# A change to a kernel

A Trainium2 kernel in Tile for eight cores. Each change is traced through the code before it is run; then its result is given, and at the end why.

## The inputs

From the reference program:

~~~python
kernel_name = 'mk_seq_preln_d1_jaxref_r8_727b3c'
_drawn_inputs = setup_float32
def setup_float32(seed: int=0):
    np.random.seed(seed)
    _w = jnp.asarray
    def _L0_attn_setup():
        import jax, jax.numpy as jnp
        import numpy as np
        EMBED_DIM = 128
        NUM_HEADS = 16
        HEAD_DIM = EMBED_DIM // NUM_HEADS
        FEATURE_EPS = 1e-06
        DEN_EPS = 1e-06
        key = jax.random.key(0)
        k_x, k_qw, k_qb, k_ow, k_ob = jax.random.split(key, 5)
        b, l = (2, 256)
        x = jax.random.normal(k_x, (b, l, EMBED_DIM), dtype=jnp.float32)
        s = 1.0 / np.sqrt(EMBED_DIM)
        qkv_w = jax.random.uniform(k_qw, (3 * EMBED_DIM, EMBED_DIM), minval=-s, maxval=s, dtype=jnp.float32)
        qkv_b = jax.random.uniform(k_qb, (3 * EMBED_DIM,), minval=-s, maxval=s, dtype=jnp.float32)
        out_w = jax.random.uniform(k_ow, (EMBED_DIM, EMBED_DIM), minval=-s, maxval=s, dtype=jnp.float32)
        out_b = jax.random.uniform(k_ob, (EMBED_DIM,), minval=-s, maxval=s, dtype=jnp.float32)
        return {'x': x, 'qkv_w': qkv_w, 'qkv_b': qkv_b, 'out_w': out_w, 'out_b': out_b}
    _L0_attn_in = _L0_attn_setup()
    def _L0_ffn_setup():
        import jax, jax.numpy as jnp
        import numpy as np
        B, S, D, E, K = (4, 256, 128, 8, 2)
        H = 4 * D
        key = jax.random.key(0)
        k0, k1, k2, k3 = jax.random.split(key, 4)
        x = jax.random.normal(k0, (B, S, D), dtype=jnp.float32)
        router_w = jax.random.normal(k1, (E, D), dtype=jnp.float32) * 0.02
        w1 = jax.random.normal(k2, (E, H, D), dtype=jnp.float32) * 0.02
        w2 = jax.random.normal(k3, (E, D, H), dtype=jnp.float32) * 0.02
        return {'x': x, 'router_w': router_w, 'w1': w1, 'w2': w2}
    _L0_ffn_in = _L0_ffn_setup()
    _d = {'L0_attn_x': _L0_attn_in['x'], 'L0_attn_qkv_w': _L0_attn_in['qkv_w'], 'L0_attn_qkv_b': _L0_attn_in['qkv_b'], 'L0_attn_out_w': _L0_attn_in['out_w'], 'L0_attn_out_b': _L0_attn_in['out_b'], 'L0_ffn_router_w': _L0_ffn_in['router_w'], 'L0_ffn_w1': _L0_ffn_in['w1'], 'L0_ffn_w2': _L0_ffn_in['w2']}
    _x0 = _d['L0_attn_x']
    _d['L0_attn_x'] = jax.random.normal(jax.random.fold_in(jax.random.key(0), 1), (4, 512, 128), dtype=_x0.dtype)
    del _x0
    return _d
def setup_float32(seed=0):
    import zlib
    import numpy as np
    out = dict(_drawn_inputs(seed))
    spreads = {}
    factors = {'L0_ffn_router_w': 5.241, 'L0_ffn_w1': 4.622, 'L0_ffn_w2': 4.574}
    for name, (base, spread) in spreads.items():
        noise = np.random.default_rng([zlib.crc32(name.encode()), seed]).standard_normal(out[name].shape)
        drawn = base * np.exp(spread * noise) if base else spread * noise
        out[name] = jnp.asarray(drawn.astype(out[name].dtype))
    for name, factor in factors.items():
        out[name] = (out[name] * factor).astype(out[name].dtype)
    return out
def setup_inputs():
    return {k: jnp.asarray(v).astype(jnp.bfloat16) for k, v in setup_float32(0).items()}
~~~

## The kernel

This version passes the check below.

~~~python
import numpy as np
import ml_dtypes
from concourse import mybir, bass
from concourse.libnrt import (
    PhysicalAddress,
    get_dma_mask_from_physical,
    logical_to_physical_core_id,
    TRN2_NUM_CORES_PER_NODE as NODE,
)
from concourse.kernels.custom_comms.operand import DstId, remote_transfer
BF = mybir.dt.bfloat16
F32 = mybir.dt.float32
ALU = mybir.AluOpType
ACTF = mybir.ActivationFunctionType
GROUPS = [list(range(8))]
def input_shard_spec():
    return {
        "L0_attn_x": (("core_a", "core_b"), None, None),
        "L0_ffn_w1": (("core_a", "core_b", "hbm"), None, None),
        "L0_ffn_w2": (("core_a", "core_b", "hbm"), None, None),
    }
def _consts():
    p = np.arange(128)
    ident = np.eye(128, dtype=np.float32)
    neg = np.where(p[:, None] > p[None, :], -1e30, 0.0)
    keep = np.where(p[:, None] > p[None, :], 0.0, 1.0)
    m01 = (((p % 32) // 8)[:, None] == np.arange(4)[None, :]).astype(np.float32)
    blk = ((p // 8)[:, None, None] == np.arange(16)[None, :, None]).astype(np.float32)
    blk = np.repeat(blk, 9, axis=2).reshape(128, 144)
    both = np.concatenate([np.zeros_like(blk), blk], axis=1)
    c = np.concatenate([ident, neg, keep, m01 * 1e-6, np.zeros((128, 4)), both], axis=1)
    return c.astype(ml_dtypes.bfloat16)
def kernel(tc, ins, outs):
    nc = tc.nc
    x, qkv_w, qkv_b = ins["L0_attn_x"], ins["L0_attn_qkv_w"], ins["L0_attn_qkv_b"]
    out_w, out_b = ins["L0_attn_out_w"], ins["L0_attn_out_b"]
    rw, w1, w2 = ins["L0_ffn_router_w"], ins["L0_ffn_w1"], ins["L0_ffn_w2"]
    out = outs[0]
    ctab = nc.inline_tensor(_consts(), name="ctab")
    par_v = nc.vector.snap(nc.vector.partition_id() % 2)
    par_p = nc.gpsimd.snap(nc.gpsimd.partition_id() % 2)
    with (
        tc.sbuf_pool(name="sb", bufs=1) as sb,
        tc.sbuf_pool(name="rot", bufs=2) as rot,
        tc.sbuf_pool(name="hid", bufs=3) as hid,
        tc.psum_pool(name="ps", bufs=1) as psm,
        tc.manual_schedule(),
    ):
        def T(name, shape, dt=BF):
            return sb.tile(shape, dt, name=name)
        count = iter(range(1000))
        def P(bank, shape, dt=F32):
            return psm.tile(shape, dt, name=f"p{next(count)}", offset=int(2048 * bank))
        x_sb = T("x_sb", [128, 4, 128])
        cst = T("cst", [128, 680])
        w1n = T("w1n", [128, 4, 128])
        wqn = T("wqn", [128, 3, 128])
        won = T("won", [128, 128])
        w2n = T("w2n", [128, 512])
        bias = T("bias", [128, 512])
        rwn = T("rwn", [8, 128])
        biasq = T("biasq", [128, 544])
        wqm = T("wqm", [128, 544])
        epsk = T("epsk", [128, 128])
        ones = T("ones", [128, 512])
        half = T("half", [128, 4], F32)
        nc.gpsimd.memset(bias[:], 0.0)
        nc.gpsimd.memset(bias[32:33, 0:256], 1e-6)
        nc.gpsimd.memset(biasq[:], 0.0)
        nc.vector.memset(ones[:], 1.0)
        nc.vector.memset(half[:], -0.5)
        nc.vector.memset(wqm[:], 0.0)
        nc.vector.memset(epsk[:], 1e-6)
        nc.sync.dma_start(out=x_sb[:], in_=x[0].rearrange("(t p) d -> p t d", p=128))
        nc.scalar.dma_start(out=cst[:], in_=ctab[:, :])
        nc.sync.dma_start(out=bias[0:1, 0:384], in_=qkv_b[:].unsqueeze(0))
        nc.scalar.dma_start(out=wqn[:], in_=qkv_w.rearrange("(p s) e -> p s e", s=3))
        nc.sync.dma_start(out=w1n[:], in_=w1[0].rearrange("(p c) d -> p c d", c=4))
        nc.sync.dma_start(out=w2n[:], in_=w2[0])
        nc.sync.dma_start(out=won[:], in_=out_w[:, :])
        nc.sync.dma_start(out=bias[0:1, 384:512], in_=out_b[:].unsqueeze(0))
        nc.sync.dma_start(out=rwn[:], in_=rw[:, :])
        gath = [nc.dram_tensor(f"gath{t}", [1024, 128], BF) for t in range(2)]
        ident = cst[:, 0:128]
        neg = cst[:, 128:256]
        keep = cst[:, 256:384]
        eps01 = cst[:, 384:388].unsqueeze(2).broadcast_to([128, 4, 128])
        blkpair = cst[:, 392:680]
        blk = cst[:, 536:680]
        warm = T("warm", [128, 1], F32)
        identf = T("identf", [8, 8], F32)
        vx = [T(f"vx{i}", [128, n, 16, 9]) for i, n in enumerate((1, 1, 2))]
        nc.scalar.activation(warm[:], half[:, 0:1], ACTF.Gelu)
        for v in vx:
            nc.gpsimd.memset(v[:, :, :, 8:9], 1.0)
        w1t_me = T("w1t_me", [128, 4, 128])
        w2o = T("w2o", [128, 4, 128])
        w1t = T("w1t", [128, 8, 512])
        w2t = T("w2t", [128, 8, 512])
        wqt = T("wqt", [128, 384])
        rsum = T("rsum", [8, 1], F32)
        rwc = T("rwc", [8, 128], F32)
        rwt = T("rwt", [128, 8], F32)
        x_own = T("x_own", [128, 2, 128])
        st = T("st", [128, 4, 6], F32)
        mv = T("mv", [128, 4, 2], F32)
        ve = [T(f"ve{i}", [128, n], F32) for i, n in enumerate((1, 1, 2))]
        rstd = [T(f"rstd{i}", [128, n], F32) for i, n in enumerate((1, 1, 2))]
        xn = [T(f"xn{i}", [128, n, 128]) for i, n in enumerate((1, 1, 2))]
        xnt = [T(f"xnt{i}", [128, n, 128]) for i, n in enumerate((1, 1, 3))]
        wot = xnt[2][:, 2, :]
        qk = [T(f"qk{t}", [128, 3, 128]) for t in range(2)]
        qr = [T(f"qr{t}", [128, 4, 128]) for t in range(2)]
        kpre = T("kpre", [128, 2, 128])
        kvm = T("kvm", [128, 2, 144])
        xn2t = T("xn2t", [128, 2, 128])
        res = [T(f"res{t}", [128, 128]) for t in range(2)]
        sc = [T(f"sc{t}", [128, 4, 4, 128]) for t in range(2)]
        def big(slot):
            return P(2 * slot, [128, 2, 4, 128])
        def fill(p, n, width=512):
            for _ in range(n):
                nc.tensor.matmul(p[:, 0].rearrange("p h q -> p (h q)")[:, 0:width], ones[:, 0:128], ones[:, 0:width],
                                 start=True, stop=True)
        def src(s):
            if s < 2:
                return x_sb[:, bass.ds(par_v * 2 + s, 1), :].rearrange("p o d -> p (o d)")
            return x_sb[:, s - 2, :]
        def bn(s):
            nc.vector.bn_stats(st[:, s, :], src(s))
        def aggr(s):
            nc.vector.bn_aggr(mv[:, s, :], st[:, s, :])
        def vee(i):
            lo, n = (0, 1, 2)[i], (1, 1, 2)[i]
            nc.vector.tensor_scalar(ve[i][:], mv[:, lo:lo + n, 1], 1e-5, None, op0=ALU.add)
            nc.gpsimd.tensor_tensor(rstd[i][:], ve[i][:], half[:, 0:n], ALU.pow)
        def norm(s):
            i, j = (s, 0) if s < 2 else (2, s - 2)
            nc.vector.tensor_scalar(xn[i][:, j, :], src(s), mv[:, s, 0:1], rstd[i][:, j:j + 1],
                                    op0=ALU.subtract, op1=ALU.mult)
        def xtrans(i):
            n = 1 if i < 2 else 2
            pt = P((5, 5, 4)[i], [128, n + (i == 2), 128], BF)
            for j in range(n):
                nc.tensor.transpose(pt[:, j, :], xn[i][:, j, :], ident)
            if i == 2:
                nc.tensor.transpose(pt[:, 2, :], won[:], ident)
            return pt
        pqk, pqr = {}, {}
        def headplanes(ap):
            return ap.rearrange("e (a x) -> e a x", a=4)[:, :, 0:128].rearrange("e a (g r) -> e a g r", g=4)[:, :, :, 0:8]
        def byhead(ap):
            return ap.rearrange("e (g a r) -> e a g r", g=4, a=4)
        def mm(out, l, r, start, stop):
            nc.tensor.matmul(out, l, r, start=start, stop=stop, skip_group_check=True)
        def bias_qk(t, n):
            mm(pqk[t][:, 0, :], bias[:, 0:128], ones[:, 0:128], True, False)
            mm(pqk[t][:, 1, :], bias[:, 128:256], ones[:, 0:128], False, False)
            mm(pqk[t][:, 2:2 + n, :], ones[:, 0:128],
               bias[:, 128:128 + 128 * n].rearrange("p (s f) -> p s f", s=n), False, False)
        def bias_qr(t):
            for a in range(4):
                mm(pqr[t][:, a, :], biasq[:, a * 128:a * 128 + 128], ones[:, 0:128], a == 0, False)
        def proj_qk(t, n):
            xt = xnt[t][:, 0, :]
            mm(pqk[t][:, 0, :], wqt[:, 0:128], xt, False, False)
            mm(pqk[t][:, 1, :], wqt[:, 128:256], xt, False, False)
            mm(pqk[t][:, 2:2 + n, :], xt, wqt[:, 128:128 + 128 * n].rearrange("p (s f) -> p s f", s=n), False, True)
        def proj_qr(t):
            for a in range(4):
                mm(pqr[t][:, a, :], wqm[:, a * 128:a * 128 + 128], xnt[t][:, 0, :], False, a == 3)
        def proj_v(t, p):
            mm(p[:, 0, :], ones[:, 0:128], bias[:, 256:384], True, False)
            mm(p[:, 0, :], xnt[t][:, 0, :], wqt[:, 256:384], False, True)
        def bias_pre():
            pqk["p"] = P(4, [128, 2, 2, 128])
            for j in range(2):
                mm(pqk["p"][:, j], ones[:, 0:128], bias[:, 128:384].rearrange("p (s f) -> p s f", s=2), j == 0, False)
        def proj_pre():
            for j in range(2):
                mm(pqk["p"][:, j], xnt[2][:, j, :], wqt[:, 128:384].rearrange("p (s f) -> p s f", s=2), False, j == 1)
        def qkevac(t):
            nc.vector.tensor_scalar(qk[t][:], pqk[t][:, 0:3], 1e-6, None, op0=ALU.max)
        def vevac(i, p):
            nc.scalar.activation(vx[i][:, :, :, 0:8], p.rearrange("p s (h e) -> p s h e", h=16), ACTF.Copy)
        def vslot(t):
            return vx[t][:, 0].rearrange("p h e -> p (h e)")
        def qrevac(t):
            nc.scalar.activation(qr[t][:], pqr[t][:], ACTF.Relu)
        def mask(p):
            for g2 in range(2):
                nc.tensor.matmul(p[:, g2], ident, neg.unsqueeze(1).broadcast_to([128, 4, 128]),
                                 start=True, stop=False)
        def sc_eps(t, half_, p, first):
            for g2 in range(2):
                r = slice(32 * (half_ * 2 + g2), 32 * (half_ * 2 + g2) + 32)
                nc.tensor.matmul(p[:, g2], qk[t][r, 1, :], eps01[r], start=first, stop=False)
        def sc_main(t, half_, p):
            for g2 in range(2):
                r = slice(32 * (half_ * 2 + g2), 32 * (half_ * 2 + g2) + 32)
                nc.tensor.matmul(p[:, g2], qk[t][r, 1, :], qr[t][r, :, :], start=False, stop=True)
        def sc_act(t, half_, p):
            nc.scalar.activation(sc[t][:, half_ * 2:half_ * 2 + 2].rearrange("p g h q -> p (g h q)"),
                                 p[:].rearrange("p g h q -> p (g h q)"), ACTF.Relu)
        def sc_dve(t, half_, p):
            nc.vector.tensor_tensor(sc[t][:, half_ * 2:half_ * 2 + 2].rearrange("p g h q -> p (g h) q"),
                                    p[:].rearrange("p g h q -> p (g h) q"),
                                    keep.unsqueeze(1).broadcast_to([128, 8, 128]), ALU.mult)
        def state(z):
            ps = P((4, 4)[z], [128, 144])
            if z == 0:
                for s in range(2):
                    v = vx[2][:, s].rearrange("p h e -> p (h e)")
                    nc.tensor.matmul(ps[:], epsk[:], v, start=(s == 0), stop=False)
                    nc.tensor.matmul(ps[:], kpre[:, s, :], v, start=False, stop=(s == 1))
            else:
                nc.tensor.matmul(ps[:], qk[0][:, 2, :], vslot(0), start=True, stop=True)
            m = blk if z else blkpair[:, bass.ds(par_v * 144, 144)]
            nc.vector.tensor_tensor(kvm[:, z, :], ps[:], m, ALU.mult)
        pav = [None, None]
        def av(t, lo=0, hi=16):
            first = pav[t] is None
            if first:
                pav[t] = P((6, 4)[t], [128, 16, 9])
            for h in range(lo, hi):
                nc.tensor.matmul(pav[t][:, h, :], sc[t][:, h // 4, h % 4, :], vx[t][:, 0, h, :],
                                 start=(first and h == lo), stop=False, skip_group_check=True)
        def av_state(t):
            paf = pav[t][:].rearrange("p h e -> p (h e)")
            for z in range(t + 1):
                nc.tensor.matmul(paf, qk[t][:, 0, :], kvm[:, z, :], start=False, stop=(z == t),
                                 skip_group_check=True)
        at = [None, None]
        att = [None, None]
        rec = [None, None]
        def quot_a(t):
            rec[t] = rot.tile([128, 16], F32, name="rec")
            nc.vector.reciprocal(rec[t][:], pav[t][:, :, 8])
        def quot_b(t):
            at[t] = rot.tile([128, 16, 8], BF, name="at")
            nc.vector.scalar_tensor_tensor(at[t][:], rec[t][:].unsqueeze(2).broadcast_to([128, 16, 8]), 1e6,
                                           pav[t][:, :, 0:8], op0=ALU.min, op1=ALU.mult)
        px = [None, None]
        pxt = [None, None]
        def attrans(t):
            pt = P((5, 5)[t], [128, 128], BF)
            nc.tensor.transpose(pt[:], at[t][:].rearrange("p h e -> p (h e)"), ident)
            att[t] = rot.tile([128, 128], BF, name="att")
            nc.vector.tensor_copy(out=att[t][:], in_=pt[:])
        def resid(t):
            px[t] = P((7, 4)[t], [128, 128])
            nc.tensor.matmul(px[t][:], ident, x_own[:, t, :], start=True, stop=False)
            nc.tensor.matmul(px[t][:], ones[:, 0:128], bias[:, 384:512], start=False, stop=False)
        def oproj(t):
            nc.tensor.matmul(px[t][:], att[t][:], wot, start=False, stop=True)
        accs = [None, None]
        rs2 = [None, None]
        mv2 = [None, None]
        x2s = [None, None]
        def ln2a(t):
            st2 = rot.tile([128, 6], F32, name="st2")
            mv2[t] = rot.tile([128, 2], F32, name="mv2")
            ve2 = rot.tile([128, 1], F32, name="ve2")
            rs2[t] = rot.tile([128, 1], F32, name="rs2")
            nc.vector.bn_stats(st2[:], px[t][:])
            nc.vector.bn_aggr(mv2[t][:], st2[:])
            nc.vector.tensor_scalar(ve2[:], mv2[t][:, 1:2], 1e-5, None, op0=ALU.add)
            nc.gpsimd.tensor_tensor(rs2[t][:], ve2[:], half[:, 0:1], ALU.pow)
        def ln2b(t):
            x2 = rot.tile([128, 128], BF, name="x2")
            nc.vector.tensor_scalar(x2[:], px[t][:], mv2[t][:, 0:1], rs2[t][:], op0=ALU.subtract, op1=ALU.mult)
            x2s[t] = x2
        def ln2c(t):
            pt = P((5, 5)[t], [128, 128], BF)
            nc.tensor.transpose(pt[:], x2s[t][:], ident)
            nc.vector.tensor_copy(out=xn2t[:, t, :], in_=pt[:])
        def acc_init(t):
            accs[t] = rot.tile([128, 128], F32, name="acc")
            nc.scalar.activation(accs[t][:], px[t][:], ACTF.Copy)
        x1t = [None, None]
        def x1tr(t):
            p = P((6, 5)[t], [128, 128])
            nc.tensor.matmul(p[:], x_own[:, t, :], ident, start=True, stop=False)
            nc.tensor.matmul(p[:], bias[:, 384:512], ones[:, 0:128], start=False, stop=False)
            nc.tensor.matmul(p[:], wot, att[t][:], start=False, stop=True)
            x1t[t] = rot.tile([128, 128], F32, name="x1t")
            nc.scalar.activation(x1t[t][:], p[:], ACTF.Copy)
        us = [None, None]
        def logits(t):
            us[t] = P((6, 5)[t], [128, 8])
            nc.tensor.matmul(us[t][:], x1t[t][:], rwt[:], start=True, stop=True)
        gates = [None, None]
        gt = [{}, {}]
        def gate_a(t):
            u = us[t]
            for n in ("m8", "d8", "th", "e8", "ge", "g8"):
                gt[t][n] = rot.tile([128, 8], F32, name=n)
            gt[t]["es"] = rot.tile([128, 1], F32, name="es")
            m8, d8, th, ge = (gt[t][n] for n in ("m8", "d8", "th", "ge"))
            nc.vector.max(m8[:], u[:])
            nc.vector.tensor_scalar(d8[:], u[:], m8[:, 0:1], 0.5, op0=ALU.subtract, op1=ALU.mult)
            nc.vector.tensor_scalar(ge[:], u[:], m8[:, 1:2], None, op0=ALU.is_ge)
        def gate_act(t):
            nc.scalar.activation(gt[t]["th"][:], gt[t]["d8"][:], ACTF.Tanh, scale=rs2[t][:])
        def gate_b(t):
            th, e8, ge, g8, es = (gt[t][n] for n in ("th", "e8", "ge", "g8", "es"))
            nc.vector.tensor_scalar(th[:], th[:], -0.5, 0.5, op0=ALU.mult, op1=ALU.add)
            yield
            nc.vector.reciprocal(th[:], th[:])
            yield
            nc.vector.tensor_scalar(e8[:], th[:], -1.0, None, op0=ALU.add, op1=ALU.add, accum_out=es[:])
            yield
            nc.vector.reciprocal(es[:], es[:])
            yield
            nc.vector.scalar_tensor_tensor(g8[:], e8[:], es[:], ge[:], op0=ALU.mult, op1=ALU.mult)
            gates[t] = g8
            yield
        hs = {}
        def up(i):
            t, ep = divmod(i, 4)
            ph = phs.pop(i, None) or big(i % 2)
            for e2 in range(2):
                for c in range(4):
                    nc.tensor.matmul(ph[:, e2, c, :], w1t[:, ep * 2 + e2, c * 128:(c + 1) * 128], xn2t[:, t, :],
                                     start=True, stop=True)
            if i < 7:
                h = hid.tile([128, 2, 4, 128], BF, name="hT")
                nc.scalar.activation(h[:], ph[:], ACTF.Gelu)
                hs[i] = (h[:, 0], h[:, 1])
            else:
                two = [sb.tile([128, 4, 128], BF, name=f"hL{e2}") for e2 in range(2)]
                for e2 in range(2):
                    nc.scalar.activation(two[e2][:], ph[:, e2], ACTF.Gelu)
                hs[i] = (two[0][:], two[1][:])
        phs = {}
        ybs = [rot.tile([128, 128], F32, name="yb") for _ in range(2)]
        def down(i):
            t, ep = divmod(i, 4)
            x1, yb = accs[t], ybs[t]
            for e2 in range(2):
                e = ep * 2 + e2
                if e == 6:
                    nc.vector.tensor_tensor(x1[:], x1[:], yb[:], ALU.add)
                py = P(6 + e % 2 if t == 0 else 4 + e % 4, [128, 128])
                for c in range(4):
                    nc.tensor.matmul(py[:], hs[i][e2][:, c, :], w2t[:, e, c * 128:(c + 1) * 128],
                                     start=(c == 0), stop=(c == 3))
                g = gates[t][:, e:e + 1]
                if e == 1:
                    nc.vector.tensor_scalar(yb[:], py[:], g, None, op0=ALU.mult)
                else:
                    a = yb if e2 and e < 6 else x1
                    nc.vector.scalar_tensor_tensor(res[t][:] if e == 7 else a[:], py[:], g, a[:],
                                                   op0=ALU.mult, op1=ALU.add)
        with tc.collective(replica_groups=GROUPS, shared_outs=[w1t[:], w2t[:]], sems=2) as cc:
            dm = big(0)
            fill(dm, 5)
            pqr[0], pqk[0] = P(2, [128, 4, 128]), P(3, [128, 3, 128])
            bn(0)
            bn(1)
            aggr(0)
            vee(0)
            aggr(1)
            vee(1)
            nc.scalar.activation(headplanes(biasq[0:1, :]), byhead(bias[0:1, 0:128]), ACTF.Copy)
            bias_qk(0, 1)
            pwq = P(4, [128, 3, 128], BF)
            for s in range(3):
                nc.tensor.transpose(pwq[:, s, :], wqn[:, s, :], ident)
            nc.scalar.activation(wqt[:].rearrange("e (p s) -> e s p", s=3), pwq[:], ACTF.Copy)
            bias_qr(0)
            bn(2)
            bn(3)
            norm(0)
            aggr(2)
            aggr(3)
            vee(2)
            pt0 = xtrans(0)
            pw1 = P(0, [128, 4, 128], BF)
            for c in range(4):
                nc.tensor.transpose(pw1[:, c, :], w1n[:, c, :], ident)
            nc.scalar.activation(w1t_me[:], pw1[:], ACTF.Copy)
            nc.vector.tensor_copy(out=headplanes(wqm[:]), in_=byhead(wqt[:, 0:128]))
            nc.vector.tensor_copy(out=xnt[0][:], in_=pt0[:])
            norm(1)
            nc.gpsimd.tensor_copy(out=identf[:], in_=cst[0:8, 0:8])
            cc.remote_dma_broadcast_einops(
                w1t[:], w1t_me[:].rearrange("p c f -> p (c f)"), remote_sem=cc.sems[0], repeat="R p f -> S p R f")
            proj_qk(0, 1)
            proj_qr(0)
            qkevac(0)
            qrevac(0)
            pt1 = xtrans(1)
            pv0 = P(6, [128, 1, 128])
            proj_v(0, pv0)
            pA0 = big(0)
            mask(pA0)
            norm(2)
            norm(3)
            vevac(0, pv0[:])
            pw2 = P(7, [128, 4, 128], BF)
            for c in range(4):
                nc.tensor.transpose(pw2[:, c, :], w2n[:].rearrange("d (p c) -> d c p", c=4)[:, c, :], ident)
            pt2 = xtrans(2)
            nc.scalar.activation(xnt[2][:], pt2[:], ACTF.Copy)
            nc.vector.tensor_copy(out=xnt[1][:], in_=pt1[:])
            nc.vector.tensor_copy(out=w2o[:], in_=pw2[:])
            cc.remote_dma_broadcast_einops(
                w2t[:], w2o[:].rearrange("p c f -> p (c f)"), remote_sem=cc.sems[1], repeat="R p f -> S p R f")
            nc.gpsimd.tensor_copy(out=x_own[:], in_=x_sb[:, bass.ds(par_p * 2, 2), :])
            nc.sync.dma_start(out=gath[0][0:256, :].rearrange("(p f) d -> p (f d)", p=128),
                              in_=x_own[:].rearrange("p t d -> p (t d)"))
            nc.sync.dma_start(out=gath[0][256:512, :].rearrange("(p f) d -> p (f d)", p=128),
                              in_=x_sb[:, 0:2].rearrange("p t d -> p (t d)"))
            for t, z in ((0, 1), (1, 0), (1, 1)):
                nc.sync.dma_start(out=gath[t][z * 512:(z + 1) * 512, :].rearrange("(p f) d -> p (f d)", p=128),
                                  in_=x_sb[:].rearrange("p t d -> p (t d)"))
            pB0 = big(1)
            sc_eps(0, 1, pB0, True)
            sc_main(0, 1, pB0)
            sc_dve(0, 1, pB0)
            sc_eps(0, 0, pA0, False)
            bias_pre()
            proj_pre()
            nc.scalar.activation(kpre[:], pqk["p"][:, :, 0], ACTF.Relu)
            vevac(2, pqk["p"][:, :, 1])
            sc_main(0, 0, pA0)
            sc_act(0, 0, pA0)
            pqk[1] = P(5, [128, 4, 128])
            bias_qk(1, 2)
            proj_qk(1, 2)
            state(0)
            pqr[1] = P(7, [128, 4, 128])
            bias_qr(1)
            proj_qr(1)
            qkevac(1)
            vevac(1, pqk[1][:, 3:4])
            qrevac(1)
            pA1, pB1 = big(0), big(1)
            mask(pB1)
            av(0, 8, 16)
            av(0, 0, 8)
            av_state(0)
            quot_a(0)
            quot_b(0)
            mask(pA1)
            sc_eps(1, 0, pA1, False)
            state(1)
            sc_eps(1, 1, pB1, False)
            sc_main(1, 0, pA1)
            sc_act(1, 0, pA1)
            attrans(0)
            resid(0)
            sc_main(1, 1, pB1)
            oproj(0)
            x1tr(0)
            fl = P(5, [128, 1, 4, 128])
            fill(fl, 2)
            cc.wait_inc(cc.sems[0], 16, acquire=[w1t[:]])
            ln2a(0)
            nc.vector.tensor_reduce(rsum[:], rwn[:], axis=mybir.AxisListType.X, op=ALU.add)
            nc.vector.tensor_scalar(rsum[:], rsum[:], 1.0 / 128, None, op0=ALU.mult)
            nc.vector.tensor_scalar(rwc[:], rwn[:], rsum[:], None, op0=ALU.subtract)
            prw = P(5, [128, 8])
            nc.tensor.transpose(prw[:], rwc[:], identf[:])
            cc.wait_inc(cc.sems[1], 16, acquire=[w2t[:]])
            sc_act(1, 1, pB1)
            acc_init(0)
            nc.vector.tensor_copy(out=rwt[:], in_=prw[:])
            logits(0)
            fl = P(5, [128, 1, 4, 128])
            fill(fl, 2, 256)
            ln2b(0)
            gate_a(0)
            gate_act(0)
            ln2c(0)
            av(1)
            av_state(1)
            up(0)
            up(1)
            gb = gate_b(0)
            quot_a(1)
            next(gb)
            quot_b(1)
            next(gb)
            attrans(1)
            next(gb)
            next(gb)
            next(gb)
            resid(1)
            oproj(1)
            x1tr(1)
            ln2a(1)
            up(2)
            logits(1)
            down(0)
            gate_a(1)
            ln2b(1)
            gate_act(1)
            ln2c(1)
            up(3)
            acc_init(1)
            down(1)
            for _ in gate_b(1):
                pass
            up(4)
            down(2)
            up(5)
            down(3)
        def gather(cg, t):
            recv = cg.sems[t]
            for arm in tc.SwitchCoreId([mybir.EngineType.Pool], n=NODE):
                me = arm.logical % 8
                dst = logical_to_physical_core_id(arm.logical - me, arm.node_id_4, trn_type="TRN2")
                ok = get_dma_mask_from_physical(arm.pa.phys, dst)
                eng = [e for e in range(16) if ok >> e & 1][-8:]
                pa = PhysicalAddress.from_phys(dst)
                cg.remote_dma_fused([remote_transfer(
                    dst_ids=[DstId(rid=pa.rid, pnc=pa.pnc)], dma_engine_mask=sum(1 << e for e in eng),
                    remote_sem=recv.sem, src=res[t][:], dst=gath[t][me * 128:(me + 1) * 128, :])])
                if me == 0:
                    cg.wait_inc(recv, 64, acquire=[gath[t][:, :]])
            nc.sync.dma_start(
                out=out.rearrange("b l d -> (b l) d").rearrange("(r t p) d -> t r (p d)", r=8, t=2)[t],
                in_=gath[t][:, :].rearrange("(r p) d -> r (p d)", r=8))
        with tc.collective(replica_groups=GROUPS, shared_outs=[gath[0][:, :], gath[1][:, :]], sems=2) as cg:
            gather(cg, 0)
            up(6)
            down(4)
            up(7)
            down(5)
            down(6)
            down(7)
            gather(cg, 1)
~~~

## The check

Each version is built for the chip and then run in the instruction-level simulator with its race detector on. The run must end, and the outputs must be finite and agree with the reference within bounds. A version can fail by a data race, a semaphore race, a deadlock, NaN or inf, wrong values, a read of memory that it has not written, or a refusal by the build. The simulator fills memory that was never written with NaN and refuses most reads of bytes that still belong to an earlier tile. Tile gives a tile its slot at its first write; tiles of one tag take their slots in the order in which the code first writes them, while other ready work may be reordered; a deadlock over slots is found when the kernel is built.

## Change 1, to the kernel above

~~~diff
--- before.py
+++ after.py
@@ -24,11 +24,10 @@
     ident = np.eye(128, dtype=np.float32)
     neg = np.where(p[:, None] > p[None, :], -1e30, 0.0)
     keep = np.where(p[:, None] > p[None, :], 0.0, 1.0)
-    m01 = (((p % 32) // 8)[:, None] == np.arange(4)[None, :]).astype(np.float32)
     blk = ((p // 8)[:, None, None] == np.arange(16)[None, :, None]).astype(np.float32)
     blk = np.repeat(blk, 9, axis=2).reshape(128, 144)
     both = np.concatenate([np.zeros_like(blk), blk], axis=1)
-    c = np.concatenate([ident, neg, keep, m01 * 1e-6, np.zeros((128, 4)), both], axis=1)
+    c = np.concatenate([ident, neg, keep, both], axis=1)
     return c.astype(ml_dtypes.bfloat16)
 def kernel(tc, ins, outs):
     nc = tc.nc
@@ -52,7 +51,7 @@
         def P(bank, shape, dt=F32):
             return psm.tile(shape, dt, name=f"p{next(count)}", offset=int(2048 * bank))
         x_sb = T("x_sb", [128, 4, 128])
-        cst = T("cst", [128, 680])
+        cst = T("cst", [128, 672])
         w1n = T("w1n", [128, 4, 128])
         wqn = T("wqn", [128, 3, 128])
         won = T("won", [128, 128])
@@ -84,9 +83,8 @@
         ident = cst[:, 0:128]
         neg = cst[:, 128:256]
         keep = cst[:, 256:384]
-        eps01 = cst[:, 384:388].unsqueeze(2).broadcast_to([128, 4, 128])
-        blkpair = cst[:, 392:680]
-        blk = cst[:, 536:680]
+        blkpair = cst[:, 384:672]
+        blk = cst[:, 528:672]
         warm = T("warm", [128, 1], F32)
         identf = T("identf", [8, 8], F32)
         vx = [T(f"vx{i}", [128, n, 16, 9]) for i, n in enumerate((1, 1, 2))]
@@ -104,8 +102,10 @@
         x_own = T("x_own", [128, 2, 128])
         st = T("st", [128, 4, 6], F32)
         mv = T("mv", [128, 4, 2], F32)
-        ve = [T(f"ve{i}", [128, n], F32) for i, n in enumerate((1, 1, 2))]
         rstd = [T(f"rstd{i}", [128, n], F32) for i, n in enumerate((1, 1, 2))]
+        keepe = T("keepe", [128, 128])
+        ks = [T(f"ks{t}", [128, 16], F32) for t in range(2)]
+        kv1 = [T(f"kv1{t}", [128, 16, 9]) for t in range(2)]
         xn = [T(f"xn{i}", [128, n, 128]) for i, n in enumerate((1, 1, 2))]
         xnt = [T(f"xnt{i}", [128, n, 128]) for i, n in enumerate((1, 1, 3))]
         wot = xnt[2][:, 2, :]
@@ -130,10 +130,9 @@
             nc.vector.bn_stats(st[:, s, :], src(s))
         def aggr(s):
             nc.vector.bn_aggr(mv[:, s, :], st[:, s, :])
-        def vee(i):
+        def rsq(i):
             lo, n = (0, 1, 2)[i], (1, 1, 2)[i]
-            nc.vector.tensor_scalar(ve[i][:], mv[:, lo:lo + n, 1], 1e-5, None, op0=ALU.add)
-            nc.gpsimd.tensor_tensor(rstd[i][:], ve[i][:], half[:, 0:n], ALU.pow)
+            nc.gpsimd.tensor_scalar(rstd[i][:], mv[:, lo:lo + n, 1], 1e-5, -0.5, op0=ALU.add, op1=ALU.pow)
         def norm(s):
             i, j = (s, 0) if s < 2 else (2, s - 2)
             nc.vector.tensor_scalar(xn[i][:, j, :], src(s), mv[:, s, 0:1], rstd[i][:, j:j + 1],
@@ -191,14 +190,14 @@
             for g2 in range(2):
                 nc.tensor.matmul(p[:, g2], ident, neg.unsqueeze(1).broadcast_to([128, 4, 128]),
                                  start=True, stop=False)
-        def sc_eps(t, half_, p, first):
+        def sc_main(t, half_, p, first):
             for g2 in range(2):
                 r = slice(32 * (half_ * 2 + g2), 32 * (half_ * 2 + g2) + 32)
-                nc.tensor.matmul(p[:, g2], qk[t][r, 1, :], eps01[r], start=first, stop=False)
-        def sc_main(t, half_, p):
-            for g2 in range(2):
-                r = slice(32 * (half_ * 2 + g2), 32 * (half_ * 2 + g2) + 32)
-                nc.tensor.matmul(p[:, g2], qk[t][r, 1, :], qr[t][r, :, :], start=False, stop=True)
+                nc.tensor.matmul(p[:, g2], qk[t][r, 1, :], qr[t][r, :, :], start=first, stop=True)
+        def eps_rows(t):
+            nc.gpsimd.tensor_reduce(ks[t][:], qk[t][:, 2, :].rearrange("p (h e) -> p h e", h=16),
+                                    axis=mybir.AxisListType.X, op=ALU.add)
+            nc.gpsimd.tensor_tensor(kv1[t][:], vx[t][:, 0], ks[t][:].unsqueeze(2).broadcast_to([128, 16, 9]), ALU.mult)
         def sc_act(t, half_, p):
             nc.scalar.activation(sc[t][:, half_ * 2:half_ * 2 + 2].rearrange("p g h q -> p (g h q)"),
                                  p[:].rearrange("p g h q -> p (g h q)"), ACTF.Relu)
@@ -227,6 +226,8 @@
                                  start=(first and h == lo), stop=False, skip_group_check=True)
         def av_state(t):
             paf = pav[t][:].rearrange("p h e -> p (h e)")
+            nc.tensor.matmul(paf, keepe[:], kv1[t][:].rearrange("p h e -> p (h e)"), start=False, stop=False,
+                             skip_group_check=True)
             for z in range(t + 1):
                 nc.tensor.matmul(paf, qk[t][:, 0, :], kvm[:, z, :], start=False, stop=(z == t),
                                  skip_group_check=True)
@@ -260,12 +261,10 @@
         def ln2a(t):
             st2 = rot.tile([128, 6], F32, name="st2")
             mv2[t] = rot.tile([128, 2], F32, name="mv2")
-            ve2 = rot.tile([128, 1], F32, name="ve2")
             rs2[t] = rot.tile([128, 1], F32, name="rs2")
             nc.vector.bn_stats(st2[:], px[t][:])
             nc.vector.bn_aggr(mv2[t][:], st2[:])
-            nc.vector.tensor_scalar(ve2[:], mv2[t][:, 1:2], 1e-5, None, op0=ALU.add)
-            nc.gpsimd.tensor_tensor(rs2[t][:], ve2[:], half[:, 0:1], ALU.pow)
+            nc.gpsimd.tensor_scalar(rs2[t][:], mv2[t][:, 1:2], 1e-5, -0.5, op0=ALU.add, op1=ALU.pow)
         def ln2b(t):
             x2 = rot.tile([128, 128], BF, name="x2")
             nc.vector.tensor_scalar(x2[:], px[t][:], mv2[t][:, 0:1], rs2[t][:], op0=ALU.subtract, op1=ALU.mult)
@@ -357,57 +356,89 @@
             fill(dm, 5)
             pqr[0], pqk[0] = P(2, [128, 4, 128]), P(3, [128, 3, 128])
             bn(0)
-            bn(1)
+            bn(2)
             aggr(0)
-            vee(0)
-            aggr(1)
-            vee(1)
+            rsq(0)
+            bn(3)
+            aggr(2)
+            aggr(3)
+            rsq(2)
             nc.scalar.activation(headplanes(biasq[0:1, :]), byhead(bias[0:1, 0:128]), ACTF.Copy)
             bias_qk(0, 1)
             pwq = P(4, [128, 3, 128], BF)
             for s in range(3):
                 nc.tensor.transpose(pwq[:, s, :], wqn[:, s, :], ident)
             nc.scalar.activation(wqt[:].rearrange("e (p s) -> e s p", s=3), pwq[:], ACTF.Copy)
-            bias_qr(0)
-            bn(2)
-            bn(3)
-            norm(0)
-            aggr(2)
-            aggr(3)
-            vee(2)
-            pt0 = xtrans(0)
             pw1 = P(0, [128, 4, 128], BF)
             for c in range(4):
                 nc.tensor.transpose(pw1[:, c, :], w1n[:, c, :], ident)
+            norm(0)
+            bn(1)
+            pt0 = xtrans(0)
+            bias_qr(0)
             nc.scalar.activation(w1t_me[:], pw1[:], ACTF.Copy)
             nc.vector.tensor_copy(out=headplanes(wqm[:]), in_=byhead(wqt[:, 0:128]))
+            aggr(1)
+            rsq(1)
             nc.vector.tensor_copy(out=xnt[0][:], in_=pt0[:])
-            norm(1)
+            norm(2)
+            norm(3)
             nc.gpsimd.tensor_copy(out=identf[:], in_=cst[0:8, 0:8])
             cc.remote_dma_broadcast_einops(
                 w1t[:], w1t_me[:].rearrange("p c f -> p (c f)"), remote_sem=cc.sems[0], repeat="R p f -> S p R f")
+            nc.gpsimd.tensor_scalar(keepe[:], keep, 1e-6, None, op0=ALU.mult)
+            proj_qr(0)
             proj_qk(0, 1)
-            proj_qr(0)
+            qrevac(0)
             qkevac(0)
-            qrevac(0)
-            pt1 = xtrans(1)
             pv0 = P(6, [128, 1, 128])
             proj_v(0, pv0)
+            vevac(0, pv0[:])
+            pt2 = xtrans(2)
+            norm(1)
             pA0 = big(0)
             mask(pA0)
-            norm(2)
-            norm(3)
-            vevac(0, pv0[:])
+            nc.vector.tensor_copy(out=xnt[2][:], in_=pt2[:])
+            pt1 = xtrans(1)
+            nc.vector.tensor_copy(out=xnt[1][:], in_=pt1[:])
+            eps_rows(0)
+            nc.gpsimd.tensor_copy(out=x_own[:], in_=x_sb[:, bass.ds(par_p * 2, 2), :])
+            pB0 = big(1)
+            sc_main(0, 0, pA0, False)
+            sc_main(0, 1, pB0, True)
+            sc_act(0, 0, pA0)
+            sc_dve(0, 1, pB0)
+            bias_pre()
+            proj_pre()
             pw2 = P(7, [128, 4, 128], BF)
             for c in range(4):
                 nc.tensor.transpose(pw2[:, c, :], w2n[:].rearrange("d (p c) -> d c p", c=4)[:, c, :], ident)
-            pt2 = xtrans(2)
-            nc.scalar.activation(xnt[2][:], pt2[:], ACTF.Copy)
-            nc.vector.tensor_copy(out=xnt[1][:], in_=pt1[:])
+            nc.scalar.activation(kpre[:], pqk["p"][:, :, 0], ACTF.Relu)
+            vevac(2, pqk["p"][:, :, 1])
+            pqk[1] = P(5, [128, 4, 128])
+            bias_qk(1, 2)
+            proj_qk(1, 2)
+            av(0, 0, 8)
+            av(0, 8, 16)
             nc.vector.tensor_copy(out=w2o[:], in_=pw2[:])
             cc.remote_dma_broadcast_einops(
                 w2t[:], w2o[:].rearrange("p c f -> p (c f)"), remote_sem=cc.sems[1], repeat="R p f -> S p R f")
-            nc.gpsimd.tensor_copy(out=x_own[:], in_=x_sb[:, bass.ds(par_p * 2, 2), :])
+            qkevac(1)
+            state(0)
+            pqr[1] = P(7, [128, 4, 128])
+            bias_qr(1)
+            proj_qr(1)
+            av_state(0)
+            qrevac(1)
+            vevac(1, pqk[1][:, 3:4])
+            pA1, pB1 = big(0), big(1)
+            mask(pA1)
+            quot_a(0)
+            quot_b(0)
+            state(1)
+            attrans(0)
+            resid(0)
+            eps_rows(1)
             nc.sync.dma_start(out=gath[0][0:256, :].rearrange("(p f) d -> p (f d)", p=128),
                               in_=x_own[:].rearrange("p t d -> p (t d)"))
             nc.sync.dma_start(out=gath[0][256:512, :].rearrange("(p f) d -> p (f d)", p=128),
@@ -415,64 +446,27 @@
             for t, z in ((0, 1), (1, 0), (1, 1)):
                 nc.sync.dma_start(out=gath[t][z * 512:(z + 1) * 512, :].rearrange("(p f) d -> p (f d)", p=128),
                                   in_=x_sb[:].rearrange("p t d -> p (t d)"))
-            pB0 = big(1)
-            sc_eps(0, 1, pB0, True)
-            sc_main(0, 1, pB0)
-            sc_dve(0, 1, pB0)
-            sc_eps(0, 0, pA0, False)
-            bias_pre()
-            proj_pre()
-            nc.scalar.activation(kpre[:], pqk["p"][:, :, 0], ACTF.Relu)
-            vevac(2, pqk["p"][:, :, 1])
-            sc_main(0, 0, pA0)
-            sc_act(0, 0, pA0)
-            pqk[1] = P(5, [128, 4, 128])
-            bias_qk(1, 2)
-            proj_qk(1, 2)
-            state(0)
-            pqr[1] = P(7, [128, 4, 128])
-            bias_qr(1)
-            proj_qr(1)
-            qkevac(1)
-            vevac(1, pqk[1][:, 3:4])
-            qrevac(1)
-            pA1, pB1 = big(0), big(1)
-            mask(pB1)
-            av(0, 8, 16)
-            av(0, 0, 8)
-            av_state(0)
-            quot_a(0)
-            quot_b(0)
-            mask(pA1)
-            sc_eps(1, 0, pA1, False)
-            state(1)
-            sc_eps(1, 1, pB1, False)
-            sc_main(1, 0, pA1)
+            nc.gpsimd.tensor_reduce(rsum[:], rwn[:], axis=mybir.AxisListType.X, op=ALU.add)
+            nc.gpsimd.tensor_scalar(rsum[:], rsum[:], 1.0 / 128, None, op0=ALU.mult)
+            nc.gpsimd.tensor_scalar(rwc[:], rwn[:], rsum[:], None, op0=ALU.subtract)
+            cc.wait_inc(cc.sems[0], 16, acquire=[w1t[:]])
+            sc_main(1, 0, pA1, False)
             sc_act(1, 0, pA1)
-            attrans(0)
-            resid(0)
-            sc_main(1, 1, pB1)
             oproj(0)
             x1tr(0)
-            fl = P(5, [128, 1, 4, 128])
-            fill(fl, 2)
-            cc.wait_inc(cc.sems[0], 16, acquire=[w1t[:]])
             ln2a(0)
-            nc.vector.tensor_reduce(rsum[:], rwn[:], axis=mybir.AxisListType.X, op=ALU.add)
-            nc.vector.tensor_scalar(rsum[:], rsum[:], 1.0 / 128, None, op0=ALU.mult)
-            nc.vector.tensor_scalar(rwc[:], rwn[:], rsum[:], None, op0=ALU.subtract)
+            mask(pB1)
+            sc_main(1, 1, pB1, False)
             prw = P(5, [128, 8])
             nc.tensor.transpose(prw[:], rwc[:], identf[:])
-            cc.wait_inc(cc.sems[1], 16, acquire=[w2t[:]])
+            nc.vector.tensor_copy(out=rwt[:], in_=prw[:])
             sc_act(1, 1, pB1)
             acc_init(0)
-            nc.vector.tensor_copy(out=rwt[:], in_=prw[:])
             logits(0)
-            fl = P(5, [128, 1, 4, 128])
-            fill(fl, 2, 256)
-            ln2b(0)
+            cc.wait_inc(cc.sems[1], 16, acquire=[w2t[:]])
             gate_a(0)
             gate_act(0)
+            ln2b(0)
             ln2c(0)
             av(1)
             av_state(1)
~~~

### Trace

1. Hunks in order.
- `_consts`: drops `m01` and its padding, so the width goes from 680 to 672.
- `cst` and its slices: `blkpair` becomes 384:672 and `blk` 528:672; `eps01` is gone.
- Tiles: `ve` goes; `keepe`, `ks`, `kv1` are new in pool `sb`.
- `vee` becomes `rsq`, one Pool `tensor_scalar` with add and pow; `ln2a` likewise.
- `sc_eps` goes; `sc_main` takes `first`; `eps_rows` is new on Pool.
- `av_state`: one more matmul, `keepe` against `kv1`.
- Body: reordering over banks 0 to 7; both `fill(fl, ...)` blocks go; `rsum`/`rwc` move from Vector to Pool; both `wait_inc` move.

2. Constant columns. ident 0:128, neg 128:256, keep 256:384, then `both` of 288 columns gives 672. `blk` starts at 384+144 = 528, and `par_v * 144` selects 0:144 or 144:288 of `blkpair`. Every slice fits and no reader of `eps01` remains.

3. Is the epsilon term still the same sum? The old score added 1e-6·Σe k[k,h,e] to the product with relu(q). `ks[t]` sums `qk[t][:, 2, :]` as 16 heads of 8, the token-major K; `kv1` multiplies `vx[t][:, 0]` (eight values and the ones column) by it. The matmul gives out[q,h,e] = Σk keepe[k,q]·ks[k,h]·v[k,h,e]. `keep` is 0 where p > f, so k ≤ q survives, scaled by 1e-6. Numerator and denominator both receive it. Across chunks, `kvm` is still multiplied by `qk[t][:, 0, :]`, which has the 1e-6 maximum. A zero denominator is not reached: each row has its own diagonal k of at least 1e-6, eight times 1e-6, about 8e-12, and `ALU.min` with 1e6 follows the reciprocal. The values agree.

4. Score accumulation. For t=0: `mask(pA0)` starts banks 0 and 1, `sc_main(0, 0, pA0, False)` adds and stops. `sc_main(0, 1, pB0, True)` starts banks 2 and 3 and is masked later by `sc_dve` with `keep`. For t=1 both `pA1` and `pB1` are masked first, then accumulated with `first=False`. Each `p[:, g2]` is 512 fp32, one 2 KiB bank, so no start clears another group. The Trainium skill, on PSUM, warns of different row tiles entering one bank; g2=0 and g2=1 use different row strips but different banks. Between mask (all rows) and the 32-row matmul, the output region is the same tile and one bank, and the skill states that matmuls start and complete in program order.

5. `pav[0]`, bank 6. `av(0, 0, 8)` now comes first, with start at h=0; `av(0, 8, 16)` has `first` False. The bits are cleared once. `av_state(0)` adds keepe with start=False, then z=0 with stop. Heads 0 to 7 need `sc_act(0, 0)`, 8 to 15 need `sc_dve(0, 1)`; both stand earlier. Bank 6 earlier held `pv0`, read by `vevac(0, pv0[:])`, which stands before. Closed.

6. Other banks.
- Bank 4: `pwq` read into `wqt`; `pt2` read into `xnt[2]`; `bias_pre` read by `kpre` and `vevac(2)`; `state(0)`; `state(1)`; `pav[1]`. Each reader precedes the next first write.
- Bank 5: `pt0`, `pt1`, `pqk[1]` (read by `qkevac(1)`, `vevac(1)`), `attrans(0)`, `prw`, `ln2c(0)`. In order.
- Bank 7: `pw2` copied to `w2o`, `pqr[1]`, then `resid(0)` after `qrevac(1)`.
- Banks 2 and 3: `pqr[0]`, `pqk[0]` evacuated by `qrevac(0)`, `qkevac(0)` before `pB0`; `mask(pB1)` after `sc_dve`.
- Banks 0 and 1: `dm`, `pw1` (copied to `w1t_me`), `pA0`, `pA1`, `up(0)`.
No tile needs a slot whose last reader is written later.

7. Can `pB1`, made by `big(1)` well before its first write, jam the slot? Its slot is taken at `mask(pB1)`, after `sc_dve(0, 1, pB0)`. Nothing between needs banks 2 or 3. It closes.

8. Normalisation order. `bn(2)`, `bn(3)`, `aggr(2)`, `aggr(3)`, `rsq(2)` stand before `norm(2)`, `norm(3)`; `bn(1)`, `aggr(1)`, `rsq(1)` before `norm(1)`. `rsq(2)` reads `mv[:, 2:4, 1]`, shape [128,2], into `rstd[2]` [128,2]. (v+1e-5)^-0.5 equals the old value. `half` is still written and read by `warm`.

9. First writes. `wot` is `xnt[2][:, 2, :]`, filled by `pt2` slot 2, the transposed `won`; `oproj(0)` reads it later. `keepe` is written whole before `av_state(0)`. `kv1[0]` comes after `qkevac(0)` and `vevac(0)`, `kv1[1]` after `qkevac(1)` and `vevac(1)`; the ones column comes from the early memset. `x_own` is written before `resid(0)` and the gath DMA. `identf` and `rwc` precede the `prw` transpose, `rwt` precedes `logits(0)`. `rs2[0]` from `ln2a(0)` precedes `gate_act(0)` and `ln2b(0)`.

10. Pool operands. `rwn`, `mv`, `qk`, `vx`, `keep` are all SBUF; none is PSUM, which Pool cannot reach. `tensor_reduce` over X writes float32 `ks` and `rsum`, so no low-precision sum. Does Pool take a free-axis reduce and a two-op add/pow with immediates? The Trainium skill recommends Vector for free-axis reduces but does not say the Pool form is illegal; pow already ran on Pool as `tensor_tensor`. This remains the least documented operand choice. The Pool chains `ks` to `kv1` and `rsum` to `rwc` keep each partition on its own core, and Tile issues the semaphores anyway.

11. Waits between cores. In written order both broadcasts precede `wait_inc(cc.sems[0], 16)`, so no core withholds a send behind a receive. `w1t` is acquired before `up(0)`, `w2t` before `down(0)`. The second broadcast needs `w2o`, which depends only on local work. The gath fills still precede entry to the `cg` collective. The removed `fl` tiles carried no data and no wait for others.

12. Weighing. Numerics, banks, first writes and waits all close. The riskiest new access is `kv1` feeding the open group in bank 6, closed by `start=False` after `av(0, 0, 8)` and by `eps_rows(0)` standing before it. A small remainder lies in the Pool reduce being refused. The forecast is a pass.

Verdict before the run: it passes the check (chance of passing: 76 in 100).

### Result

The version was refused by the build.

~~~text
AssertionError: tensor_scalar on nc.gpsimd: op0=add and op1=pow must each be one of bypass, add, subtract, mult, max, min, is_equal, is_gt, is_ge, is_le, is_lt, the Pool engine's TENSOR_SCALAR op set (neuron-cc: NCC_IXCG966 "Instruction engine check failed (Pool)"; a bit-vector op pair is a Vector-engine-only form there, NCC_IBIR766). not_equal and the bit-vector ops run on nc.vector.tensor_scalar; divide, pow, mod and abs_max on neither engine's tensor_scalar
~~~

## Trying a fix

The message refuses a `tensor_scalar` on `nc.gpsimd` whose `op0` is add and `op1` is pow: Pool's list for that instruction holds add but not pow, and Vector's `tensor_scalar` has no pow either. The change brought the pair in with `rsq`, called first as `rsq(0)`, and repeats it in `ln2a`. Step 10 asked about this pair but rested on the old `tensor_tensor` form, a different instruction. The kernel that passed ran `ALU.pow` as a Pool `tensor_tensor` against `half`, which is float32 and set to -0.5. A repair has to supply the power in that form at both places. The add is in the list, so it can stay on Pool and write the result tile, which the power then rewrites in place. Vector stays relieved, and `ve` and `ve2` stay removed.

~~~diff
--- before.py
+++ after.py
@@ -133,5 +133,6 @@
         def rsq(i):
             lo, n = (0, 1, 2)[i], (1, 1, 2)[i]
-            nc.gpsimd.tensor_scalar(rstd[i][:], mv[:, lo:lo + n, 1], 1e-5, -0.5, op0=ALU.add, op1=ALU.pow)
+            nc.gpsimd.tensor_scalar(rstd[i][:], mv[:, lo:lo + n, 1], 1e-5, None, op0=ALU.add)
+            nc.gpsimd.tensor_tensor(rstd[i][:], rstd[i][:], half[:, 0:n], ALU.pow)
         def norm(s):
             i, j = (s, 0) if s < 2 else (2, s - 2)
@@ -265,5 +266,6 @@
             nc.vector.bn_stats(st2[:], px[t][:])
             nc.vector.bn_aggr(mv2[t][:], st2[:])
-            nc.gpsimd.tensor_scalar(rs2[t][:], mv2[t][:, 1:2], 1e-5, -0.5, op0=ALU.add, op1=ALU.pow)
+            nc.gpsimd.tensor_scalar(rs2[t][:], mv2[t][:, 1:2], 1e-5, None, op0=ALU.add)
+            nc.gpsimd.tensor_tensor(rs2[t][:], rs2[t][:], half[:, 0:1], ALU.pow)
         def ln2b(t):
             x2 = rot.tile([128, 128], BF, name="x2")
~~~

Both pow pairs are gone, and the remaining Pool `tensor_scalar` ops are add, mult and subtract, all in the printed list. The in-place power reads and writes the same elements, in float32, with equal shapes, and no tile is added. The first refusal came at `rsq(0)`, so it may hide a later one: the Pool `tensor_reduce` over X in `eps_rows` and for `rsum` is the main risk. A pass is somewhat more likely than not. Chance of passing: 57 in 100.

The patched version was refused by the build.

~~~text
AssertionError: assertion failed: (engine == EngineType::DVE &&
matches!(axis, AxisListType::X | AxisListType::XY | AxisListType::XYZ |
AxisListType::XYZW)) ||
(engine == EngineType::Pool &&
matches!(axis, AxisListType::C | AxisListType::XYZWC))
~~~

### A second try, on top of the first

The first fault is gone: no pow is named any more, and a second fault that it hid now shows. The assertion allows the axes `X`, `XY`, `XYZ` and `XYZW` only on `EngineType::DVE`, which is Vector, and gives `EngineType::Pool` only `C` and `XYZWC`. The message names no call, but the change put two reductions over `AxisListType.X` on `nc.gpsimd`: `ks` in `eps_rows`, and `rsum` from `rwn`. The call `eps_rows(0)` comes first in the body. Step 12 left a Pool reduce as its remainder. Both sums run along the free dimension, so a repair has to issue them from `nc.vector`. The product `kv1` and the scaling and subtraction behind `rsum` are no reductions, so they stay on Pool, and the epsilon matmul stays as the change made it.

~~~diff
--- before.py
+++ after.py
@@ -197,5 +197,5 @@
                 nc.tensor.matmul(p[:, g2], qk[t][r, 1, :], qr[t][r, :, :], start=first, stop=True)
         def eps_rows(t):
-            nc.gpsimd.tensor_reduce(ks[t][:], qk[t][:, 2, :].rearrange("p (h e) -> p h e", h=16),
+            nc.vector.tensor_reduce(ks[t][:], qk[t][:, 2, :].rearrange("p (h e) -> p h e", h=16),
                                     axis=mybir.AxisListType.X, op=ALU.add)
             nc.gpsimd.tensor_tensor(kv1[t][:], vx[t][:, 0], ks[t][:].unsqueeze(2).broadcast_to([128, 16, 9]), ALU.mult)
@@ -449,5 +449,5 @@
                 nc.sync.dma_start(out=gath[t][z * 512:(z + 1) * 512, :].rearrange("(p f) d -> p (f d)", p=128),
                                   in_=x_sb[:].rearrange("p t d -> p (t d)"))
-            nc.gpsimd.tensor_reduce(rsum[:], rwn[:], axis=mybir.AxisListType.X, op=ALU.add)
+            nc.vector.tensor_reduce(rsum[:], rwn[:], axis=mybir.AxisListType.X, op=ALU.add)
             nc.gpsimd.tensor_scalar(rsum[:], rsum[:], 1.0 / 128, None, op0=ALU.mult)
             nc.gpsimd.tensor_scalar(rwc[:], rwn[:], rsum[:], None, op0=ALU.subtract)
~~~

Both X reductions now meet the Vector arm of the assertion, and no other Pool reduction is printed. Their inputs are SBUF tiles written earlier, `ks` and `rsum` are float32, and Tile orders the Pool readers behind Vector. No tile or slot is added. The written order of banks 0 to 7 and the waits close as traced. What remains is a third refusal or a race that the build errors still hide, which weighs less than the two faults now mended. Chance of passing: 80 in 100.

The patched version passed the check.

The build accepts both engine moves and the check passes; the version was not run on a chip. The two patches together cure both refusals. They give up the power as part of one `tensor_scalar`, and the Pool form of two sums: `rsum` is again summed on Vector. "A repair has to issue them from `nc.vector`" is too strong: halving adds with Pool's `tensor_tensor` could also form `ks`. "A repair has to supply the power in that form" likewise: a `Sqrt` activation and Vector's reciprocal would also do.

## Why change 1 failed

Two build rules decide the case, and both come from the messages. An op of a `tensor_scalar` must belong to that instruction's own set, and pow is in it on neither engine. A `tensor_reduce` along the free dimension belongs to Vector, while Pool's takes the partition axis or all axes. No schedule or value matters to either.

Before the change, the power was a Pool `tensor_tensor` with `half` as its exponent, and the one `tensor_reduce`, for `rsum`, stood on Vector.

On a chip. The build refuses this version, so no program exists and nothing reaches a chip.

The trace in hindsight. Step 10 went wrong. It asked about "a two-op add/pow with immediates" and answered only with "pow already ran on Pool as `tensor_tensor`". That carries an operation from one instruction to another without checking that `tensor_scalar` has it. The printed code gave a warning: the kernel that passed spent a Vector add, a `ve` tile and the constant tile `half` on the power, although a Pool `tensor_scalar` would have needed none of them.

Step 10 also doubted the Pool reduce, but only noted that the skill does not say it is illegal. Step 12 kept that doubt as "a small remainder", and the run of the first try bore it out. The same step dropped the pow form, which was refused first. Step 8 checked the order, the shapes and the value of the power, not whether the instruction has it. The patched version leaves the bank order and the waits as traced, and it passed.

To carry over. When a change puts an operation into another instruction, as here a Pool `tensor_tensor` pow into a `tensor_scalar`, or moves an instruction to another engine, as here a `tensor_reduce` from Vector to Pool, check the operation and the axis against what that instruction takes on that engine; that pow builds as `tensor_tensor` on Pool does not show it for `tensor_scalar`.
